# Rescheduling of the output projection, the second feed-forward and the query gate inside attention blocks 16 to 31

A Trainium2 kernel in raw Bass for eight cores, reviewed for correctness before it was run.

## The reference

~~~python
import numpy as np
import jax
import jax.numpy as jnp
def _softmax(x, axis=-1):
    return jax.nn.softmax(x, axis=axis)
def _gelu(x):
    return jax.nn.gelu(x, approximate=True)
def _silu(x):
    return jax.nn.silu(x)
def _sigmoid(x):
    return jax.nn.sigmoid(x)
def _layernorm(x, axis=-1, eps=1e-5):
    m = jnp.mean(x, axis=axis, keepdims=True)
    v = jnp.var(x, axis=axis, keepdims=True)
    return (x - m) / jnp.sqrt(v + eps)
def _scatter_add(tgt, idx, src, axis=0):
    return tgt.at[idx].add(src)
def _segment_sum(src, seg, n):
    return jax.ops.segment_sum(src, seg, n)
kernel_name = 'mk_hybrid_d1_jaxref_1024_7cc195'
def setup_inputs(seed: int = 0):
    np.random.seed(seed)
    _w = jnp.asarray
    def _L0_attn_a_setup():
        import jax, jax.numpy as jnp
        import numpy as np
        D = 1024
        def _bind(a, b):
            return jnp.fft.irfft(jnp.fft.rfft(a, axis=-1) * jnp.fft.rfft(b, axis=-1), n=a.shape[-1], axis=-1)
        def _unbind(s, q):
            return jnp.fft.irfft(jnp.fft.rfft(s, axis=-1) * jnp.conj(jnp.fft.rfft(q, axis=-1)), n=q.shape[-1], axis=-1)
        key = jax.random.key(seed)
        ks = jax.random.split(key, 7)
        scale = 1.0 / np.sqrt(D)
        x = jax.random.normal(ks[0], (4, 4096, D), dtype=jnp.float32)
        Wq = jax.random.normal(ks[1], (D, D), dtype=jnp.float32) * scale
        Wk = jax.random.normal(ks[2], (D, D), dtype=jnp.float32) * scale
        Wv = jax.random.normal(ks[3], (D, D), dtype=jnp.float32) * scale
        bq = jnp.zeros((D,), jnp.float32)
        bk = jnp.zeros((D,), jnp.float32)
        bv = jnp.zeros((D,), jnp.float32)
        return {'x': x, 'Wq': Wq, 'bq': bq, 'Wk': Wk, 'bk': bk, 'Wv': Wv, 'bv': bv}
    _L0_attn_a_in = _L0_attn_a_setup()
    def _L0_attn_b_setup():
        import jax, jax.numpy as jnp
        import numpy as np
        DIM = 1024
        HEADS = 16
        HEAD_DIM = DIM // HEADS
        THRESH = 0.29514
        SHARP = 15.0
        LN_EPS = 1e-05
        NORM_EPS = 1e-12
        def _l2norm(t):
            n = jnp.sqrt(jnp.sum(t * t, axis=-1, keepdims=True))
            return t / jnp.maximum(n, NORM_EPS)
        key = jax.random.key(seed)
        ks = jax.random.split(key, 8)
        s = 1.0 / np.sqrt(DIM)
        sg = 1.0 / np.sqrt(HEAD_DIM)
        return {'x': jax.random.normal(ks[0], (2, 2048, DIM), dtype=jnp.float32), 'Wq': jax.random.uniform(ks[1], (DIM, DIM), jnp.float32, -s, s), 'Wk': jax.random.uniform(ks[2], (DIM, DIM), jnp.float32, -s, s), 'Wv': jax.random.uniform(ks[3], (DIM, DIM), jnp.float32, -s, s), 'gq': jax.random.uniform(ks[4], (HEAD_DIM,), jnp.float32, -sg, sg), 'gk': jax.random.uniform(ks[5], (HEAD_DIM,), jnp.float32, -sg, sg), 'Wo': jax.random.uniform(ks[6], (DIM, DIM), jnp.float32, -s, s), 'bo': jax.random.uniform(ks[7], (DIM,), jnp.float32, -s, s), 'ln_w': jnp.ones((DIM,), jnp.float32), 'ln_b': jnp.zeros((DIM,), jnp.float32)}
    _L0_attn_b_in = _L0_attn_b_setup()
    def _L0_ffn_setup():
        import jax, jax.numpy as jnp
        import numpy as np
        TOP_K = 2
        key = jax.random.key(seed)
        k1, k2, k3, k4 = jax.random.split(key, 4)
        B_, S, D = (4, 8192, 1024)
        E, R = (8, 16)
        x = jax.random.normal(k1, (B_, S, D), dtype=jnp.float32)
        Wg = jax.random.normal(k2, (D, E), dtype=jnp.float32) * 0.02
        A = jax.random.normal(k3, (E, D, R), dtype=jnp.float32) * 0.02
        Bm = jax.random.normal(k4, (E, R, D), dtype=jnp.float32) * 0.02
        return {'x': x, 'Wg': Wg, 'A': A, 'B': Bm}
    _L0_ffn_in = _L0_ffn_setup()
    _d = {
        "L0_attn_a_x": _L0_attn_a_in["x"],
        "L0_attn_a_Wq": _L0_attn_a_in["Wq"],
        "L0_attn_a_bq": _L0_attn_a_in["bq"],
        "L0_attn_a_Wk": _L0_attn_a_in["Wk"],
        "L0_attn_a_bk": _L0_attn_a_in["bk"],
        "L0_attn_a_Wv": _L0_attn_a_in["Wv"],
        "L0_attn_a_bv": _L0_attn_a_in["bv"],
        "L0_attn_b_Wq": _L0_attn_b_in["Wq"],
        "L0_attn_b_Wk": _L0_attn_b_in["Wk"],
        "L0_attn_b_Wv": _L0_attn_b_in["Wv"],
        "L0_attn_b_gq": _L0_attn_b_in["gq"],
        "L0_attn_b_gk": _L0_attn_b_in["gk"],
        "L0_attn_b_Wo": _L0_attn_b_in["Wo"],
        "L0_attn_b_bo": _L0_attn_b_in["bo"],
        "L0_attn_b_ln_w": _L0_attn_b_in["ln_w"],
        "L0_attn_b_ln_b": _L0_attn_b_in["ln_b"],
        "L0_ffn_Wg": _L0_ffn_in["Wg"],
        "L0_ffn_A": _L0_ffn_in["A"],
        "L0_ffn_B": _L0_ffn_in["B"],
    }
    _x0 = _d["L0_attn_a_x"]
    _d["L0_attn_a_x"] = jax.random.normal(jax.random.fold_in(jax.random.key(seed), 1), (8, 2048, 1024), dtype=_x0.dtype)
    del _x0
    return _d
def reference(L0_attn_a_x, L0_attn_a_Wq, L0_attn_a_bq, L0_attn_a_Wk, L0_attn_a_bk, L0_attn_a_Wv, L0_attn_a_bv, L0_attn_b_Wq, L0_attn_b_Wk, L0_attn_b_Wv, L0_attn_b_gq, L0_attn_b_gk, L0_attn_b_Wo, L0_attn_b_bo, L0_attn_b_ln_w, L0_attn_b_ln_b, L0_ffn_Wg, L0_ffn_A, L0_ffn_B):
    def _L0_attn_a_ref(x, Wq, bq, Wk, bk, Wv, bv):
        import jax, jax.numpy as jnp
        import numpy as np
        D = 1024
        def _bind(a, b):
            return jnp.fft.irfft(jnp.fft.rfft(a, axis=-1) * jnp.fft.rfft(b, axis=-1), n=a.shape[-1], axis=-1)
        def _unbind(s, q):
            return jnp.fft.irfft(jnp.fft.rfft(s, axis=-1) * jnp.conj(jnp.fft.rfft(q, axis=-1)), n=q.shape[-1], axis=-1)
        q = jnp.einsum('bsd,de->bse', x, Wq) + bq
        k = jnp.einsum('bsd,de->bse', x, Wk) + bk
        v = jnp.einsum('bsd,de->bse', x, Wv) + bv
        x_k = _bind(k, v)
        s = jnp.sum(x_k, axis=1, keepdims=True)
        out = _unbind(s, q)
        return out
    def _L0_attn_b_ref(x, Wq, Wk, Wv, gq, gk, Wo, bo, ln_w, ln_b):
        import jax, jax.numpy as jnp
        import numpy as np
        DIM = 1024
        HEADS = 16
        HEAD_DIM = DIM // HEADS
        THRESH = 0.29514
        SHARP = 15.0
        LN_EPS = 1e-05
        NORM_EPS = 1e-12
        def _l2norm(t):
            n = jnp.sqrt(jnp.sum(t * t, axis=-1, keepdims=True))
            return t / jnp.maximum(n, NORM_EPS)
        B, T, D = x.shape
        mu = jnp.mean(x, axis=-1, keepdims=True)
        var = jnp.mean((x - mu) ** 2, axis=-1, keepdims=True)
        x_norm = (x - mu) / jnp.sqrt(var + LN_EPS) * ln_w + ln_b
        def split_heads(t):
            return t.reshape(B, T, HEADS, HEAD_DIM).transpose(0, 2, 1, 3)
        q = _l2norm(split_heads(x_norm @ Wq))
        k = _l2norm(split_heads(x_norm @ Wk))
        v = split_heads(x @ Wv)
        align = jnp.einsum('bhtd,bhsd->bhts', q, k)
        resonance = jax.nn.sigmoid((align - THRESH) * SHARP)
        gate_q = jnp.einsum('bhtd,d->bht', q, gq)
        gate_k = jnp.einsum('bhsd,d->bhs', k, gk)
        modulation = resonance * gate_q[..., :, None] * gate_k[..., None, :]
        collapse = jnp.einsum('bhts,bhsd->bhtd', modulation, v)
        collapse = collapse.transpose(0, 2, 1, 3).reshape(B, T, D)
        return collapse @ Wo + bo
    def _L0_ffn_ref(x, Wg, A, B):
        import jax, jax.numpy as jnp
        import numpy as np
        TOP_K = 2
        D = x.shape[-1]
        E = Wg.shape[-1]
        xs = x.reshape(-1, D)
        gate_logits = xs @ Wg
        topw, sel = jax.lax.top_k(gate_logits, TOP_K)
        topw = jax.nn.softmax(topw.astype(jnp.float32), axis=-1).astype(x.dtype)
        cw = jnp.sum(jax.nn.one_hot(sel, E, dtype=x.dtype) * topw[..., None], axis=1)
        h = jnp.einsum('td,edr->ter', xs, A)
        hw = h * cw[..., None]
        out = jnp.einsum('ter,erd->td', hw, B)
        return out.reshape(x.shape)
    x = L0_attn_a_x
    x = x + _L0_attn_a_ref(_layernorm(x, axis=-1), L0_attn_a_Wq, L0_attn_a_bq, L0_attn_a_Wk, L0_attn_a_bk, L0_attn_a_Wv, L0_attn_a_bv)
    x = x + _L0_ffn_ref(_layernorm(x, axis=-1), L0_ffn_Wg, L0_ffn_A, L0_ffn_B)
    x = x + _L0_attn_b_ref(_layernorm(x, axis=-1), L0_attn_b_Wq, L0_attn_b_Wk, L0_attn_b_Wv, L0_attn_b_gq, L0_attn_b_gk, L0_attn_b_Wo, L0_attn_b_bo, L0_attn_b_ln_w, L0_attn_b_ln_b)
    x = x + _L0_ffn_ref(_layernorm(x, axis=-1), L0_ffn_Wg, L0_ffn_A, L0_ffn_B)
    return x
~~~

## The kernel before

This version passed the check below.

Parts that the change does not touch are left out, as marked.

~~~python
from collections import namedtuple
import numpy as np
import concourse.bass as bass
import concourse.mybir as mybir
from concourse.bass_utils import run_bass_kernel_spmd
from concourse.ap import AP
F32 = mybir.dt.float32
BF16 = mybir.dt.bfloat16
AF = mybir.ActivationFunctionType
ALU = mybir.AluOpType
AX = mybir.AxisListType
D = 1024
DC = 8
H = 16
HP = 8
HD = 64
NE = 8
NR = 16
T = 2048
TC = 16
THRESH = 0.29514
SHARP = 15.0
EPS = 1e-5
AWN = NE * NR + NE
XS = 5
def Sems(nc, stage, names):
    return namedtuple(stage, names)(*[nc.alloc_semaphore(f"{stage}_{n}")
                                      for n in names.split()])
def build_core():
    nc = bass.Bass("TRN2", target_bir_lowering=False)
    dram = {"x": nc.dram_tensor("x", [T, D], F32, kind="ExternalInput")}
    for nm, shp in [("aWq", [D, D]), ("aWk", [D, D]), ("aWv", [D, D]),
# ... lines 33 to 37 left out
        dram[nm] = nc.dram_tensor(nm, shp, F32, kind="ExternalInput")
    dy = nc.dram_tensor("y", [T, D], F32, kind="ExternalOutput")
    dskew = nc.dram_tensor("skew", [128 * 2177], BF16, kind="Internal")
    ds3 = nc.dram_tensor("s3", [3 * D], BF16, kind="Internal")
    drn = nc.dram_tensor("rn", [24 * 4096], F32, kind="Internal")
    dxb1 = nc.dram_tensor("xb1", [T, D], F32, kind="Internal")
    def xrows(dt_, tc):
        return dt_.ap()[128 * tc:128 * (tc + 1), :]
    ones_row = nc.alloc_sbuf_tensor([1, 512], BF16)
    ones_col = nc.alloc_sbuf_tensor([128, 1], BF16)
    ident = nc.alloc_sbuf_tensor([128, 128], BF16)
    E2rep = nc.alloc_sbuf_tensor([128, 128], BF16)
    identf = nc.alloc_sbuf_tensor([128, 128], F32)
    lnwc = nc.alloc_sbuf_tensor([128, DC], F32)
    lnbc = nc.alloc_sbuf_tensor([128, DC], F32)
    lnbh = nc.alloc_sbuf_tensor([128, DC], BF16)
    qkb = nc.alloc_sbuf_tensor([128, 2 * DC], F32)
    mhalf = nc.alloc_sbuf_tensor([128, 1], F32)
    mvB = nc.alloc_sbuf_tensor([128, 2 * TC], F32)
    mvC = nc.alloc_sbuf_tensor([128, 2 * TC], F32)
    mvD = nc.alloc_sbuf_tensor([128, 2 * TC], F32)
    veps = nc.alloc_sbuf_tensor([128, TC], F32)
    rsB = nc.alloc_sbuf_tensor([128, TC], F32)
    nmB = nc.alloc_sbuf_tensor([128, TC], F32)
    rsD = nc.alloc_sbuf_tensor([128, TC], F32)
    nmD = nc.alloc_sbuf_tensor([128, TC], F32)
    w2C = nc.alloc_sbuf_tensor([128, 2 * TC], F32)
    r2C = nc.alloc_sbuf_tensor([128, 2 * TC], F32)
    nmC = nc.alloc_sbuf_tensor([128, TC], F32)
    swC = nc.alloc_sbuf_tensor([128, TC], F32)
    cfac = nc.alloc_sbuf_tensor([128, TC], F32)
    m8 = nc.alloc_sbuf_tensor([128, 2 * 8], F32)
    nsum = nc.alloc_sbuf_tensor([128, 2], F32)
    sg8 = nc.alloc_sbuf_tensor([128, 2 * 8], F32)
    cw8 = nc.alloc_sbuf_tensor([128, 2 * 8], F32)
    AW = nc.alloc_sbuf_tensor([128, DC * AWN], BF16)
    B_all = nc.alloc_sbuf_tensor([128, D], BF16)
    gq2rep = nc.alloc_sbuf_tensor([128, 128], BF16)
    E2C = nc.alloc_sbuf_tensor([128, 2], F32)
    E2b = nc.alloc_sbuf_tensor([128, 2], BF16)
    rr = nc.alloc_sbuf_tensor([128, 2 * 32], F32)
    graw = nc.alloc_sbuf_tensor([128, 32], F32)
    gat = nc.alloc_sbuf_tensor([128, 32], F32)
    rT = nc.alloc_sbuf_tensor([32, 2 * 128], F32)
    gk2 = nc.alloc_sbuf_tensor([128, 2], BF16)
    gcol = nc.alloc_sbuf_tensor([128, 2], F32)
    usumb = nc.alloc_sbuf_tensor([128, DC], BF16)
    bqcol = nc.alloc_sbuf_tensor([128, DC], BF16)
    ntok = nc.alloc_sbuf_tensor([1, 1], BF16)
    st6 = nc.alloc_sbuf_tensor([128, 2 * 12], F32)
    scf1 = nc.alloc_sbuf_tensor([128, 1024], F32)
    scb1 = nc.alloc_sbuf_tensor([128, 1024], BF16)
    xt = nc.alloc_sbuf_tensor([128, XS * 1024], F32)
    brow = nc.alloc_sbuf_tensor([1, D], BF16)
    Wb0 = nc.alloc_sbuf_tensor([128, DC * 1024], BF16)
    fmA = nc.alloc_sbuf_tensor([128, DC * T], BF16)
    act2 = nc.alloc_sbuf_tensor([128, TC * 1024], BF16)
    Wb1 = nc.alloc_sbuf_tensor([128, DC * 1024], BF16)
    act1 = nc.alloc_sbuf_tensor([128, TC * 1024], BF16)
    act3 = nc.alloc_sbuf_tensor([128, TC * 1024], BF16)
    colT = act2
    RB = AP(xt.ap().tensor, 0, [[XS * 1024, 128], [1, 2048]]).bitcast(BF16)
# ... lines 100 to 105 left out
    def salloc(shape, dt_):
        g_ = nc.sbuf_tensor(shape, dt_)
# ... lines 108 to 131 left out
    pA = nc.alloc_psum_tensor([128, 1024], F32)
    pB = nc.alloc_psum_tensor([128, 1024], F32)
    pP1 = nc.alloc_psum_tensor([128, 1024], F32)
    pP2 = nc.alloc_psum_tensor([128, 1024], F32)
# ... lines 136 to 144 left out
    SROW = ((pA, 0), (pB, 0), (pP1, 0), (pP2, 0), (pA, 0), (pA, 512), (pB, 0), (pB, 512))
# ... lines 146 to 161 left out
    def rotated(ic, nn):
        a = (512 * nn - 128 * ic) % 1024
        w = min(512, 1024 - a)
        return ((0, a, w),) if w == 512 else ((0, a, w), (w, 0, 512 - w))
    def block_at(b):
        if b < 16:
            hp, q = b // 2, b % 2
        else:
            hp, q = b % HP, 2 + (b - 16) // HP
        return hp, T * hp + 512 * q
    JOBS = [jb for hp in range(HP) for jb in (("K", hp), ("A", hp))]
    JOBS += [("B", hp) for hp in range(HP)]
    NJ = len(JOBS)
    CHUNKS = [(j, c) for j in range(NJ) for c in range(4 if JOBS[j][0] == "K" else 2)]
    NCH = len(CHUNKS)
    END = [sum(4 if kind == "K" else 2 for kind, _ in JOBS[:j + 1]) for j in range(NJ)]
    PRE = END[JOBS.index(("K", 2))]
    JPRE = 4
    def job_tiles(j):
        return 16 if JOBS[j][0] == "K" else 8
    def job_ended(n):
        return [j for j in range(JPRE, NJ) if END[j] == n]
    def chunk_dst(n):
        j, c = CHUNKS[n]
        kind, hp = JOBS[j]
        o = T * hp + 512 * c + (1024 if kind == "B" else 0)
        return (act3 if kind == "K" else act2)[:, o:o + 512]
    def chunk_bias(n):
        kind, hp = JOBS[CHUNKS[n][0]]
        return qkb[:, hp:hp + 1] if kind == "K" else qkb[:, DC + hp:DC + hp + 1]
    def chunk_sq(n):
        return sqb[:, 512 * (n % 8):512 * (n % 8) + 512]
    def chunk_ps(n):
        if n >= PRE:
            return pP2[:, 0:512]
        return psab(n // 2)[:, 512 * (n % 2):512 * (n % 2) + 512]
    def chunk_rb(n):
        j, c = CHUNKS[n]
        o = 512 * c + (0 if JOBS[j][0] == "K" else 2048)
        return Rb[:, o:o + 512]
    SUMMED = [JPRE + sum(5 * (END[j] - PRE) + 4 < i for j in range(JPRE, NJ))
              for i in range(TC * 32)]
    TURNED = [(i > 1) + (i > 3) + 2 + sum(5 * (END[j] - PRE + 3) + 1 < i
                                          for j in range(JPRE, NJ))
              for i in range(TC * 32)]
    SCALED = {0: 2, 4: 3, 8: 4, 12: 5, 16: 6}
    SCALED.update({2 * TC * hp: END[JOBS.index(("A", hp))] for hp in range(1, HP)})
    SCALED.update({TC * (2 * HP + hp): END[JOBS.index(("B", hp))] for hp in range(HP)})
    KIN = 12
    WO_STEPS = {3: (0, 1, 2), 4: (3, 4, 5), 5: (6,), 6: (7, 8),
                8: (0, 1), 9: (2, 3), 10: (4, 5), 11: (6, 7, 8)}
    def d_tp(k):
        return pTb[:, 1024:2048] if k < KIN else pEb[:, 0:1024]
    def d_h(k):
        return (pP2 if k < KIN else pP1)[:, 512:512 + AWN]
    def d_w(k):
        return (pTb if k < KIN else pEb)[:, 1536:1664]
    su = Sems(nc, "setup", "v id pool g gq0 gq1 gk0 gk1")
    wl = Sems(nc, "wload", "aWk aWv aWq abk abv bvb abq bWv bWo bbo")
    wf = Sems(nc, "wfold", "lw lb bb ld0 ld1 fold copy mm acc")
    fw = Sems(nc, "ffnw", "wg wa wb")
    lnA = Sems(nc, "lnA", "ld0 ld1 ld2 ld3 ld4 st rt app mm ev us")
    sg = Sems(nc, "gramS", "row left ea ev")
    gp = Sems(nc, "gramP", "mm ev lmm lev")
    gh = Sems(nc, "gramH", "mm ea ev wr")
    sk = Sems(nc, "skew", "rd mm ea ev s3 circ")
    wq = Sems(nc, "wqT", "mm ea ev")
    mp = Sems(nc, "mproj", "mm ev bmm bev")
    lnA_ld = (lnA.ld0, lnA.ld1, lnA.ld2, lnA.ld3, lnA.ld4)
    ao = Sems(nc, "aout", "mm ev ld0 ld1 ld2 ld3 ld4")
    FFSEM = "st rt app tp xe hm gd gs hw tw we om oe"
    ffB = Sems(nc, "ffB", FFSEM + " st0 st1 st2 st3 st4")
    lnC = Sems(nc, "lnC", "st rt app mm ev")
    bv = Sems(nc, "bv", "mm ev")
    pr = Sems(nc, "prep", "pj sq ce sp ss cl rt tr te wr rk rq nm vs")
    at = Sems(nc, "att", "al sg av gm ge ev")
    wo = Sems(nc, "wo", "mm ev")
    ffD = Sems(nc, "ffD", FFSEM + " ld0 ld1 ld2 ld3 st0 st1 st2 st3")
    ao_ld = (ao.ld0, ao.ld1, ao.ld2, ao.ld3, ao.ld4)
    ffB_st = (ffB.st0, ffB.st1, ffB.st2, ffB.st3, ffB.st4)
    ffD_ld = (ffD.ld0, ffD.ld1, ffD.ld2, ffD.ld3)
    ffD_st = (ffD.st0, ffD.st1, ffD.st2, ffD.st3)
    def xrow(k):
        return xt[:, 1024 * (k % XS):1024 * (k % XS) + 1024]
    def xdslot(k):
        return k % 3 if k < TC - 1 else 3
    def xdrow(k):
        return xrow(2 + k % 3) if k < TC - 1 else xrow(0)
    def half(buf, k, n=1024):
        return buf[:, n * (k % 2):n * (k % 2) + n]
    def pool_prog(g):
        n = 0
        def fence(instr):
            nonlocal n
            n += 1
            instr.then_inc(su.g, 1)
            g.wait_ge(su.g, n)
        ordered = 0
        def in_order(instr):
            nonlocal ordered
# ... lines 262 to 289 left out
        for k in range(TC):
            norm_root(lnA.st, lnA.rt, mvB, rsB, nmB, k)
            if k == 10:
                wload(Wb0, "aWv", wl.aWv)
            elif k == 13:
                wload(Wb1, "aWk", wl.aWk)
        wload(act3, "aWq", wl.aWq)
# ... lines 297 to 380 left out
        def job_root(j):
            m = 2 * job_tiles(j)
            g.wait_ge(pr.cl, j + 1)
            v_ = half(rr, j, 32)[:, 0:m]
            root = g.tensor_tensor(v_, v_, AP(mhalf.ap().tensor, 0, [[1, 128], [0, m]]),
# ... lines 386 to 403 left out
        def square(n):
            g.wait_ge(pr.ce, n - PRE + 1)
            g.wait_ge(pr.ss, CHUNKS[n - 8][0] + 1)
            g.tensor_tensor(chunk_sq(n), chunk_dst(n), chunk_dst(n), ALU.mult
                            ).then_inc(pr.sp, 1)
        for hp in range(JPRE // 2):
            job_root(2 * hp)
            job_root(2 * hp + 1)
            v_scale(hp)
        for n in range(PRE, NCH + 2):
            for j in job_ended(n - 1):
                job_root(j)
                if JOBS[j][0] == "A":
                    v_scale(JOBS[j][1])
            if n < NCH:
                square(n)
            if n == END[JOBS.index(("K", HP - 1))]:
# ... lines 421 to 425 left out
    SETUP_G = 15
    def sync_prog(y):
# ... lines 428 to 475 left out
        def load_x1(k):
            if k == TC - 1:
                y.wait_ge(at.av, 32 * TC)
            elif k >= 3:
                y.wait_ge(ffD_st[k % 3], 16 * (k // 3))
            else:
                y.wait_ge(ffB_st[2 + k], 48)
                y.wait_ge(pr.nm, NCH if k == 2 else END[JOBS.index(("K", HP - 1))])
            y.dma_start(out=xdrow(k), in_=xrows(dxb1, k)).then_inc(ffD_ld[xdslot(k)], 16)
        def store_y(k):
# ... lines 486 to 488 left out
        for j in range(2, XS):
            y.wait_ge(ffB_st[j], 48)
        for j in range(NJ):
            key, w = JOBS[j][0] == "K", 128 * job_tiles(j)
            y.wait_ge(pr.te, j + 1)
            y.dma_start(out=AP(drn, 4096 * j, [[128, 2 * job_tiles(j)], [1, 128]]),
                        in_=half(rT, j, 128)[0:2 * job_tiles(j), :]).then_inc(pr.wr, 16)
# ... lines 496 to 517 left out
    def tensor_prog(t):
# ... lines 519 to 535 left out
        def ffn_h(ff, k, ps):
# ... lines 537 to 539 left out
            mm.then_inc(ff.hm, 1)
        def ffn_tw(ff, k, ps):
            t.wait_ge(ff.hw, k + 1)
            t.transpose(ps, half(hwb, k, 128), ident[:]).then_inc(ff.tw, 1)
# ... lines 544 to 552 left out
        def s_mm(r, k):
            xa_ = act1[:, 1024 * k:1024 * (k + 1)]
            ps, w = s_psum(r), 1024 - 128 * r
            for a in range(0, w, 512):
                e = min(a + 512, w)
                mm = t.matmul(ps[:, a:e], xa_[:, 128 * r:128 * (r + 1)],
                              xa_[:, 128 * r + a:128 * r + e],
# ... lines 560 to 641 left out
        for j in range(DC):
            t.wait_ge(gp.ev, j + 1)
            for ic in range(DC):
                for nn in range(2):
                    for c, a, w in rotated(ic, nn):
                        t.matmul(pP1[:, 512 * nn + c:512 * nn + c + w],
                                 Wb1[:, 1024 * j + 128 * ic:1024 * j + 128 * (ic + 1)],
                                 prow(j)[:, a:a + w],
                                 start=(j == 0 and ic == 0), stop=False)
        t.wait_ge(wl.abk, 16)
        t.wait_ge(gp.lev, 1)
        for ic in range(DC):
            for nn in range(2):
                for c, a, w in rotated(ic, nn):
                    mm = t.matmul(pP1[:, 512 * nn + c:512 * nn + c + w],
                                  bkrow[0:1, 128 * ic:128 * (ic + 1)],
                                  plrow[0:1, a:a + w], start=False,
                                  stop=(ic == DC - 1 and c + w == 512))
        mm.then_inc(gh.mm, 1)
        t.wait_ge(wl.aWq, 16)
# ... lines 662 to 734 left out
        def chunk(n, part=range(DC)):
            kind, hp = JOBS[CHUNKS[n][0]]
            W_ = Wb1 if kind == "K" else Wb0
            if part[0] == 0:
                if n == 0:
                    t.wait_ge(wf.fold, 8)
                    t.wait_ge(ao.ev, TC)
                elif n == 2:
                    t.wait_ge(bv.ev, 2 * TC)
                    t.wait_ge(lnC.ev, TC)
                    t.wait_ge(wf.fold, 16)
                elif n > PRE:
                    t.wait_ge(pr.ce, n - PRE)
                elif 4 <= n < PRE:
                    t.wait_ge(pr.sq, n - 3)
            c = CHUNKS[n][1] + (2 if kind == "B" else 0)
            for dc in part:
                mm = (t.matmul if n < PRE else by_columns)(
                    chunk_ps(n), W_[:, 1024 * dc + 128 * hp:1024 * dc + 128 * (hp + 1)],
                    fmA[:, T * dc + 512 * c:T * dc + 512 * (c + 1)],
                    start=(dc == 0), stop=(dc == DC - 1))
            if part[-1] == DC - 1:
                mm.then_inc(pr.pj, 1)
        def bank_free(sums, turns, gates):
            t.wait_ge(pr.cl, sums)
            t.wait_ge(pr.te, turns)
            if gates:
                t.wait_ge(at.ge, gates)
        def job_sums(j, turns, gates):
# ... lines 764 to 768 left out
            else:
                bank_free(j, turns, gates)
            if END[j] <= PRE:
                t.wait_ge(pr.sq, END[j])
            else:
                t.wait_ge(pr.sp, END[j] - PRE)
            n0 = END[j] - job_tiles(j) // 4
            for tc in range(job_tiles(j)):
# ... lines 777 to 785 left out
        def job_turn(j, sums, gates):
            bank_free(sums, j, gates)
            t.wait_ge(pr.rt, j + 1)
            t.matmul(pP2[0:32, 640:768], half(rr, j, 32), identf[:], start=True, stop=True
# ... lines 790 to 795 left out
        for it in range(TC + 3):
# ... lines 797 to 811 left out
            if 2 <= it <= TC + 1:
                t.wait_ge(ffB.xe, min(it, TC))
                norm_tp(lnC.app, it - 2, xnb, lnC.mm, pTb)
            if 1 <= it <= TC:
                ffn_tw(ffB, it - 1, pW)
            if it >= 3:
                v_proj(it - 3, 1)
# ... lines 819 to 833 left out
        chunk(10)
        job_sums(2, 2, 0)
        chunk(11)
        chunk(12)
        job_sums(3, 2, 0)
        for n in range(13, PRE):
            chunk(n)
        def kq_step(i):
            m, r = i // 5, i % 5
            gates = (i + 4) // TC
            if i in (1, 3):
                job_turn(2 + i // 2, 4, gates)
            if r < 4 and PRE + m < NCH:
                chunk(PRE + m, range(2 * r, 2 * r + 2))
            if r == 4:
                for j in job_ended(PRE + m):
                    job_sums(j, TURNED[i], gates)
            if r == 1:
                for j in job_ended(PRE + m - 3):
                    job_turn(j, SUMMED[i], gates)
        def scores(i):
            b, sc = i // TC, i % TC
            hp, q0 = block_at(b)
            ps = psab(i)
            if i in SCALED:
                t.wait_ge(pr.nm, SCALED[i])
            for a in range(2):
                mm = t.matmul(ps[:, 512 * a:512 * (a + 1)],
                              act3[64 * a:64 * a + 64,
                                   T * hp + 128 * sc:T * hp + 128 * (sc + 1)],
                              act2[64 * a:64 * a + 64, q0:q0 + 512],
                              start=True, stop=True)
            mm.then_inc(at.al, 1)
        def key_sums(i):
            b, sc = i // TC, i % TC
            hp, _ = block_at(b)
            if sc == 0 and b >= 2:
                t.wait_ge(at.ev, b - 1)
            for a in range(2):
                mm = t.matmul(pP1[64 * a:64 * a + 64, 512 * (b % 2):512 * (b % 2) + 512],
                              act1[:, 1024 * sc + 128 * hp + 64 * a:
                                   1024 * sc + 128 * hp + 64 * (a + 1)],
                              RB[:, 1024 * (i % 4) + 512 * a:
                                 1024 * (i % 4) + 512 * (a + 1)],
                              start=(sc == 0), stop=(sc == TC - 1))
            mm.then_inc(at.av, 1)
        def gate_q(b):
            _, q0 = block_at(b)
            if b <= 2 * HP:
                bank_free(SUMMED[TC * b + 12], TURNED[TC * b + 12], b)
            else:
                t.wait_ge(at.ge, b)
            if b >= 17:
                t.wait_ge(ffD.we, min(b - 16, KIN))
            if b > 16 + KIN:
                t.wait_ge(ffD.oe, 2 * KIN)
            by_columns(pP2[:, 512:1024], gq2rep, act2[:, q0:q0 + 512],
                       start=True, stop=True).then_inc(at.gm, 1)
        def wo_mm(f, j, ps):
            tc, nn = f // 2, f % 2
            if j < HP:
                return (by_columns if tc < KIN else t.matmul)(
                    ps, colT[:, T * j + 128 * tc:T * j + 128 * (tc + 1)],
                    Wb1[:, 1024 * j + 512 * nn:1024 * j + 512 * (nn + 1)],
                    start=(j == 0), stop=False)
            return (by_columns if tc < KIN else t.matmul)(
                ps, ones_row[0:1, 0:128], brow[0:1, 512 * nn:512 * (nn + 1)],
                start=False, stop=True)
        t.wait_ge(ffB.oe, TC)
        t.wait_ge(pr.sq, PRE)
        for i in range(32 * TC + 2):
            if i >= 2:
                t.wait_ge(at.sg, i - 1)
            if i < 32 * TC:
                scores(i)
            if i >= 2 and (i - 2) % (2 * TC) == 0 and i < 2 * TC * HP:
                t.wait_ge(pr.vs, i // (2 * TC) + 1)
            if i >= 2:
                key_sums(i - 2)
            b, sc = i // TC, i % TC
            if sc == 11 and b < 32:
                gate_q(b)
            if b <= 16:
                kq_step(i)
            if b < 16 or b == 32:
                continue
            w, k = b - 16, b - 17
            if w < KIN and sc in (3, 8):
                f = 2 * w + (sc == 8)
                t.wait_ge(wo.ev, f)
                if sc == 3 and k >= 1:
                    t.wait_ge(ffD.oe, 2 * k)
                if sc == 3 and w == 0:
                    t.wait_ge(pr.ce, NCH - PRE)
                    t.wait_ge(at.ev, 16)
                    t.wait_ge(wl.bWo, 16)
                    t.wait_ge(wl.bbo, 16)
                if sc == 3 and w == 8:
                    t.wait_ge(at.ev, 24)
            if w < KIN and sc in WO_STEPS:
                for j in WO_STEPS[sc]:
                    mm = wo_mm(2 * w + (sc >= 8), j, pP2[:, 0:512])
                    if j == HP:
                        mm.then_inc(wo.mm, 1)
            if 0 <= k < KIN:
                if sc == 2:
                    if k >= 1:
                        t.wait_ge(ffD.oe, 2 * k)
                    t.wait_ge(at.ge, b)
                    norm_tp(ffD.app, k, xab, ffD.tp, d_tp(k))
                elif sc == 5:
                    t.wait_ge(ffD.xe, k + 1)
                    for dc in range(4):
                        ffn_h_mm(k, d_h(k), dc, by_columns)
                elif sc == 6:
                    for dc in range(4, DC):
                        mm = ffn_h_mm(k, d_h(k), dc, by_columns)
                    mm.then_inc(ffD.hm, 1)
                elif sc == 10:
                    ffn_tw(ffD, k, d_w(k))
                elif sc == 13:
                    t.wait_ge(ffD.we, k + 1)
                    t.wait_ge(wo.ev, 2 * min(w + 1, KIN))
                    ffn_o_mm(k, pP2[:, 0:512], 0, by_columns).then_inc(ffD.om, 1)
                elif sc == 14:
                    t.wait_ge(at.ge, b + 1)
                    ffn_o_mm(k, pP2[:, 512:1024], 1, by_columns).then_inc(ffD.om, 1)
        def wo_tile(w):
            for f in (2 * w, 2 * w + 1):
                if w >= KIN + 2:
                    t.wait_ge(wo.ev, f - 3)
                ps = psab(w)[:, 512 * (f % 2):512 * (f % 2) + 512]
                for j in range(HP):
                    wo_mm(f, j, ps)
                wo_mm(f, HP, ps).then_inc(wo.mm, 1)
        def tail_tp(k):
            if k > KIN:
                t.wait_ge(ffD.xe, k)
            norm_tp(ffD.app, k, xab, ffD.tp, d_tp(k))
        def tail_h(k):
            if k > KIN:
                t.wait_ge(ffD.we, k)
            ffn_h(ffD, k, d_h(k))
        def tail_o(k):
            t.wait_ge(ffD.we, k + 1)
            t.wait_ge(ffD.oe, 2 * k)
            for nn in range(2):
                ffn_o_mm(k, pP2[:, 512 * nn:512 * (nn + 1)], nn, t.matmul
                         ).then_inc(ffD.om, 1)
        t.wait_ge(at.sg, 32 * TC)
        t.wait_ge(at.ev, 32)
        t.wait_ge(at.ge, 32)
        wo_tile(12)
        wo_tile(13)
        tail_tp(12)
        wo_tile(14)
        tail_h(12)
        tail_tp(13)
        wo_tile(15)
        ffn_tw(ffD, 12, d_w(12))
        tail_o(12)
        for k in range(13, TC):
            tail_h(k)
            if k + 1 < TC:
                tail_tp(k + 1)
            ffn_tw(ffD, k, d_w(k))
            tail_o(k)
    def vector_prog(v):
        v.memset(ones_row[:], 1.0)
        v.memset(ntok[:], float(T))
        v.memset(ones_col[:], 1.0).then_inc(su.v, 1)
        def row_stats(xv, mv, k, sem):
            st = half(st6, k, 12)
            v.bn_stats(st[:, 0:6], xv[:, 0:512])
            v.bn_stats(st[:, 6:12], xv[:, 512:1024])
            v.drain()
            v.bn_aggr(mv[:, 2 * k:2 * k + 2], st).then_inc(sem, 1)
        def gate_top(ff, k, ps):
            v.wait_ge(ff.hm, k + 1)
            m = half(m8, k, 8)
# ... lines 1014 to 1081 left out
        for it in range(TC + 1):
# ... lines 1083 to 1087 left out
            if it >= 1:
                gate_top(ffB, it - 1, pH)
            if it < TC:
                v.drain()
# ... lines 1092 to 1105 left out
        def job_clamp(j):
# ... lines 1107 to 1114 left out
            v.tensor_scalar(AP(rr.ap().tensor, 32 * (j % 2), [[64, 128], [1, m], [m, 2]]),
                            pP2[:, 512:512 + 2 * m].rearrange("p (t a) -> p t a", a=2),
                            1e-24, None, ALU.max).then_inc(pr.cl, 1)
        def job_evict(j):
            v.wait_ge(pr.tr, j + 1)
            if j >= 2:
                v.wait_ge(pr.wr, 16 * (j - 1))
            v.tensor_copy(half(rT, j, 128), pP2[0:32, 640:768]).then_inc(pr.te, 1)
        def chunk_scale(n):
            j = CHUNKS[n][0]
# ... lines 1125 to 1133 left out
        def kq_step(i):
            m, r = i // 5, i % 5
            if r == 4 and PRE + m < NCH:
                v.wait_ge(pr.pj, PRE + m + 1)
                v.tensor_scalar(chunk_dst(PRE + m), pP2[:, 0:512], chunk_bias(PRE + m),
                                None, ALU.add).then_inc(pr.ce, 1)
            if r == 0:
                for j in job_ended(PRE + m - 1):
                    job_clamp(j)
            if i in (2, 4):
# ... lines 1144 to 1146 left out
            if r == 2:
                for j in job_ended(PRE + m - 3):
                    job_evict(j)
                for j in job_ended(PRE + m - 5):
                    job_scale(j)
        job_clamp(0)
# ... lines 1153 to 1159 left out
        def wo_add(f):
            w, nn = f // 2, f % 2
            ps = pP2[:, 0:512] if w < KIN else psab(w)[:, 512 * nn:512 * (nn + 1)]
            v.wait_ge(wo.mm, f + 1)
            if nn == 0:
                v.wait_ge(ffD_ld[xdslot(w)], 16 * (w // 3 + 1) if w < TC - 1 else 16)
            xv = xdrow(w)[:, 512 * nn:512 * (nn + 1)]
            v.tensor_tensor(xv, ps, xv, ALU.add).then_inc(wo.ev, 1)
        def d_apply(k):
            v.wait_ge(ffD.rt, k + 1)
            if k >= 2:
                v.wait_ge(ffD.tp, k - 1)
            v.tensor_scalar(half(xab, k), xdrow(k), mvD[:, 2 * k:2 * k + 1],
                            rsD[:, k:k + 1], ALU.subtract, ALU.mult).then_inc(ffD.app, 1)
        def d_tp_copy(k):
            v.wait_ge(ffD.tp, k + 1)
            if k >= 2:
                v.wait_ge(ffD.hm, k - 1)
            v.tensor_copy(half(xaT, k), d_tp(k)).then_inc(ffD.xe, 1)
        def d_add(k, nn):
            xv = xdrow(k)[:, 512 * nn:512 * (nn + 1)]
            v.wait_ge(ffD.om, 2 * k + nn + 1)
            v.tensor_tensor(xv, pP2[:, 512 * nn:512 * (nn + 1)], xv, ALU.add
                            ).then_inc(ffD.oe, 1)
        def gated_sums(b):
            _, o = block_at(b)
            v.wait_ge(at.av, TC * (b + 1))
            v.drain()
            v.tensor_tensor(colT[:, o:o + 512], pP1[:, 512 * (b % 2):512 * (b % 2) + 512],
                            gqs, ALU.mult).then_inc(at.ev, 1)
            v.drain()
        for i in range(16 * TC):
            b, sc = i // TC, i % TC
            if sc == 2 and b >= 1:
                gated_sums(b - 1)
            if sc == 12:
                v.wait_ge(at.gm, b + 1)
                v.tensor_copy(gqs, pP2[:, 512:1024]).then_inc(at.ge, 1)
            kq_step(i)
        for b in range(16, 32):
            w, k = b - 16, b - 17
            if b == 16:
                for i in range(16 * TC, 16 * TC + 5):
                    kq_step(i)
            if 0 <= k < KIN:
                d_apply(k)
            if b >= 1:
                gated_sums(b - 1)
            if 0 <= k < KIN:
                d_tp_copy(k)
                gate_top(ffD, k, d_h(k))
            if 0 <= w < KIN:
                wo_add(2 * w)
            if b == 16:
                for i in range(16 * TC + 5, 17 * TC):
                    kq_step(i)
            if 0 <= k < KIN:
                gate_apply(ffD, k, d_h(k))
                gate_tp(ffD, k, d_w(k), 2)
            v.wait_ge(at.gm, b + 1)
            v.tensor_copy(gqs, pP2[:, 512:1024]).then_inc(at.ge, 1)
            if 0 <= w < KIN:
                wo_add(2 * w + 1)
                v.drain()
                row_stats(xdrow(w), mvD, w, ffD.st)
            if 0 <= k < KIN:
                d_add(k, 0)
                d_add(k, 1)
        gated_sums(31)
        def wo_tile(w):
            wo_add(2 * w)
            wo_add(2 * w + 1)
        def tile_stats(w):
            v.drain()
            row_stats(xdrow(w), mvD, w, ffD.st)
        wo_tile(12)
        tile_stats(12)
        wo_tile(13)
        tile_stats(13)
        wo_tile(14)
        gate_top(ffD, 12, d_h(12))
        tile_stats(14)
        gate_apply(ffD, 12, d_h(12))
        wo_tile(15)
        gate_tp(ffD, 12, d_w(12), 2)
        tile_stats(15)
        d_add(12, 0)
        d_add(12, 1)
        for k in range(13, TC):
            gate_top(ffD, k, d_h(k))
            gate_apply(ffD, k, d_h(k))
            gate_tp(ffD, k, d_w(k), 2)
            d_add(k, 0)
            d_add(k, 1)
    def scalar_prog(s):
        def row_apply(ff_rt, k, xv, buf, free, rs_, nm_, app):
            s.wait_ge(ff_rt, k + 1)
            if k >= 2:
                s.wait_ge(free, k - 1)
            s.activation(half(buf, k), xv, AF.Identity, bias=nm_, scale=rs_
                         ).then_inc(app, 1)
        def row_tp(ff, k, ps):
            s.wait_ge(ff.tp, k + 1)
# ... lines 1263 to 1305 left out
        for i in range(DC):
            evict(act2[:, 1024 * i:1024 * (i + 1)], psab(i)[:], mp.mm, i + 1, mp.ev)
        def v_evict(k, nn):
            s.wait_ge(bv.mm, 2 * k + nn + 1)
            s.activation(act1[:, 1024 * k + 512 * nn:1024 * k + 512 * (nn + 1)],
                         pB[:, 512 * nn:512 * (nn + 1)], AF.Copy,
                         scale=cfac[:, k:k + 1]).then_inc(bv.ev, 1)
        for it in range(TC + 3):
            if 1 <= it <= TC:
                row_tp(ffB, it - 1, pTb[:, 0:1024])
            if 2 <= it <= TC + 1:
                k = it - 2
                row_apply(lnC.rt, k, xrow(k), xnb, lnC.mm, r2C[:, 2 * k:2 * k + 1],
                          nmC[:, k:k + 1], lnC.app)
            if 1 <= it <= TC:
                gate_sig(ffB, it - 1, pH)
            if it >= 3:
                v_evict(it - 3, 0)
            if 2 <= it <= TC + 1:
                k = it - 2
                s.wait_ge(lnC.mm, k + 1)
                s.activation(AP(fmA.ap().tensor, 128 * k,
                                [[DC * T, 128], [T, 8], [1, 128]]),
                             pTb[:, 0:1024].rearrange("p (j q) -> p j q", j=8),
                             AF.Copy).then_inc(lnC.ev, 1)
            if it < TC:
                row_apply(ffB.rt, it, xrow(it), xab, ffB.tp, rsB[:, it:it + 1],
                          nmB[:, it:it + 1], ffB.app)
            if it >= 3:
                v_evict(it - 3, 1)
        s.wait_ge(wf.acc, 2 * DC)
        for n in range(PRE):
            s.wait_ge(pr.pj, n + 1)
            if n >= 8:
                s.wait_ge(pr.ss, CHUNKS[n - 8][0] + 1)
            s.activation(chunk_dst(n), chunk_ps(n), AF.Identity, bias=chunk_bias(n))
            s.activation(chunk_sq(n), chunk_ps(n), AF.Square, bias=chunk_bias(n)
                         ).then_inc(pr.sq, 1)
        s.wait_ge(lnC.app, TC)
        s.wait_ge(ffB.st0, 64)
        s.wait_ge(ffB.st1, 48)
        for i in range(32 * TC):
            s.wait_ge(at.al, i + 1)
            if i >= 4:
                s.wait_ge(at.av, i - 3)
            s.activation(RB[:, 1024 * (i % 4):1024 * (i % 4) + 1024], psab(i)[:],
                         AF.Sigmoid, bias=-THRESH * SHARP, scale=SHARP
                         ).then_inc(at.sg, 1)
            b, sc = i // TC, i % TC
            if sc == 8 and 17 <= b < 17 + KIN:
                gate_sig(ffD, b - 17, d_h(b - 17))
        def d_apply(k):
            row_apply(ffD.rt, k, xdrow(k), xab, ffD.tp, rsD[:, k:k + 1], nmD[:, k:k + 1],
                      ffD.app)
        d_apply(12)
        for k in range(12, TC):
            row_tp(ffD, k, d_tp(k))
            if k + 1 < TC:
                d_apply(k + 1)
            gate_sig(ffD, k, d_h(k))
    with nc.Block() as block:
        @block.tensor
        def _(t):
            tensor_prog(t)
        @block.vector
        def _(v):
            vector_prog(v)
        @block.scalar
        def _(s):
            scalar_prog(s)
        @block.gpsimd
        def _(g):
            pool_prog(g)
        @block.sync
        def _(y):
            sync_prog(y)
    return nc
_IN_MAP = [
    ("x", "L0_attn_a_x"),
    ("aWq", "L0_attn_a_Wq"), ("aWk", "L0_attn_a_Wk"), ("aWv", "L0_attn_a_Wv"),
    ("abq", "L0_attn_a_bq"), ("abk", "L0_attn_a_bk"), ("abv", "L0_attn_a_bv"),
    ("bWq", "L0_attn_b_Wq"), ("bWk", "L0_attn_b_Wk"), ("bWv", "L0_attn_b_Wv"),
    ("bWo", "L0_attn_b_Wo"), ("bgq", "L0_attn_b_gq"), ("bgk", "L0_attn_b_gk"),
    ("bbo", "L0_attn_b_bo"), ("blnw", "L0_attn_b_ln_w"),
    ("blnb", "L0_attn_b_ln_b"),
    ("fWg", "L0_ffn_Wg"), ("fA", "L0_ffn_A"), ("fB", "L0_ffn_B"),
]
def kernel(**inputs):
    B = inputs["L0_attn_a_x"].shape[0]
    nc = build_core()
    in_maps = []
    for b in range(B):
        m = {}
        for knm, inm in _IN_MAP:
            a = np.ascontiguousarray(np.asarray(inputs[inm], dtype=np.float32))
            if knm == "x":
                a = np.ascontiguousarray(a[b])
            m[knm] = a
        in_maps.append(m)
# ... lines 1405 to 1407 left out
~~~

## The change

The change spreads the PE work that rides along with attention blocks 16 to 31 more evenly over each block's sixteen steps. The first output-projection half starts at step 1 where its inputs are already known to be ready, and at step 3 for the two tiles that depend on fresh columns. The feed-forward transpose, gating matmuls and output matmuls each move about one step later, and the query gate of these blocks moves from step 11 to step 12. The vector and scalar programs are reordered to match, so that `wo_add(2 * w)` frees its bank earlier.

~~~diff
--- before.py
+++ after.py
@@ -207,10 +207,11 @@
     SCALED = {0: 2, 4: 3, 8: 4, 12: 5, 16: 6}
     SCALED.update({2 * TC * hp: END[JOBS.index(("A", hp))] for hp in range(1, HP)})
     SCALED.update({TC * (2 * HP + hp): END[JOBS.index(("B", hp))] for hp in range(HP)})
     KIN = 12
-    WO_STEPS = {3: (0, 1, 2), 4: (3, 4, 5), 5: (6,), 6: (7, 8),
-                8: (0, 1), 9: (2, 3), 10: (4, 5), 11: (6, 7, 8)}
+    WO_A = {1: (0, 1), 2: (2,), 4: (3, 4), 5: (5, 6), 6: (7, 8)}
+    WO_A_NEW = {3: (0,), 4: (1, 2), 5: (3, 4, 5), 6: (6, 7, 8)}
+    WO_B = {8: (0, 1), 9: (2, 3), 10: (4, 5), 11: (6,), 12: (7, 8)}
     def d_tp(k):
         return pTb[:, 1024:2048] if k < KIN else pEb[:, 0:1024]
     def d_h(k):
         return (pP2 if k < KIN else pP1)[:, 512:512 + AWN]
@@ -879,9 +880,9 @@
             mm.then_inc(at.av, 1)
         def gate_q(b):
             _, q0 = block_at(b)
             if b <= 2 * HP:
-                bank_free(SUMMED[TC * b + 12], TURNED[TC * b + 12], b)
+                bank_free(SUMMED[TC * b + 13], TURNED[TC * b + 13], b)
             else:
                 t.wait_ge(at.ge, b)
             if b >= 17:
                 t.wait_ge(ffD.we, min(b - 16, KIN))
@@ -910,53 +911,58 @@
                 t.wait_ge(pr.vs, i // (2 * TC) + 1)
             if i >= 2:
                 key_sums(i - 2)
             b, sc = i // TC, i % TC
-            if sc == 11 and b < 32:
+            if sc == 11 and b < 16:
                 gate_q(b)
             if b <= 16:
                 kq_step(i)
             if b < 16 or b == 32:
                 continue
             w, k = b - 16, b - 17
-            if w < KIN and sc in (3, 8):
+            wo_a = WO_A_NEW if w % 8 == 0 else WO_A
+            if w < KIN and sc in (min(wo_a), 8):
                 f = 2 * w + (sc == 8)
                 t.wait_ge(wo.ev, f)
-                if sc == 3 and k >= 1:
+                if sc < 8 and k >= 1:
                     t.wait_ge(ffD.oe, 2 * k)
-                if sc == 3 and w == 0:
-                    t.wait_ge(pr.ce, NCH - PRE)
+                if sc < 8 and w == 0:
                     t.wait_ge(at.ev, 16)
                     t.wait_ge(wl.bWo, 16)
                     t.wait_ge(wl.bbo, 16)
-                if sc == 3 and w == 8:
+                    t.wait_ge(pr.ce, NCH - PRE)
+                    t.wait_ge(pr.cl, NJ)
+                    t.wait_ge(pr.te, NJ)
+                if sc < 8 and w == 8:
                     t.wait_ge(at.ev, 24)
-            if w < KIN and sc in WO_STEPS:
-                for j in WO_STEPS[sc]:
+            if sc == 11 and 0 <= k < KIN:
+                ffn_tw(ffD, k, d_w(k))
+            wo_steps = wo_a if sc < 8 else WO_B
+            if w < KIN and sc in wo_steps:
+                for j in wo_steps[sc]:
                     mm = wo_mm(2 * w + (sc >= 8), j, pP2[:, 0:512])
                     if j == HP:
                         mm.then_inc(wo.mm, 1)
+            if sc == 12:
+                gate_q(b)
             if 0 <= k < KIN:
-                if sc == 2:
+                if sc == 3:
                     if k >= 1:
                         t.wait_ge(ffD.oe, 2 * k)
                     t.wait_ge(at.ge, b)
                     norm_tp(ffD.app, k, xab, ffD.tp, d_tp(k))
-                elif sc == 5:
+                elif sc == 6:
                     t.wait_ge(ffD.xe, k + 1)
                     for dc in range(4):
                         ffn_h_mm(k, d_h(k), dc, by_columns)
-                elif sc == 6:
+                elif sc == 7:
                     for dc in range(4, DC):
                         mm = ffn_h_mm(k, d_h(k), dc, by_columns)
                     mm.then_inc(ffD.hm, 1)
-                elif sc == 10:
-                    ffn_tw(ffD, k, d_w(k))
-                elif sc == 13:
+                elif sc == 14:
                     t.wait_ge(ffD.we, k + 1)
                     t.wait_ge(wo.ev, 2 * min(w + 1, KIN))
                     ffn_o_mm(k, pP2[:, 0:512], 0, by_columns).then_inc(ffD.om, 1)
-                elif sc == 14:
                     t.wait_ge(at.ge, b + 1)
                     ffn_o_mm(k, pP2[:, 512:1024], 1, by_columns).then_inc(ffD.om, 1)
         def wo_tile(w):
             for f in (2 * w, 2 * w + 1):
@@ -1206,11 +1212,12 @@
             if b >= 1:
                 gated_sums(b - 1)
             if 0 <= k < KIN:
                 d_tp_copy(k)
-                gate_top(ffD, k, d_h(k))
             if 0 <= w < KIN:
                 wo_add(2 * w)
+            if 0 <= k < KIN:
+                gate_top(ffD, k, d_h(k))
             if b == 16:
                 for i in range(16 * TC + 5, 17 * TC):
                     kq_step(i)
             if 0 <= k < KIN:
@@ -1351,9 +1358,9 @@
             s.activation(RB[:, 1024 * (i % 4):1024 * (i % 4) + 1024], psab(i)[:],
                          AF.Sigmoid, bias=-THRESH * SHARP, scale=SHARP
                          ).then_inc(at.sg, 1)
             b, sc = i // TC, i % TC
-            if sc == 8 and 17 <= b < 17 + KIN:
+            if sc == 9 and 17 <= b < 17 + KIN:
                 gate_sig(ffD, b - 17, d_h(b - 17))
         def d_apply(k):
             row_apply(ffD.rt, k, xdrow(k), xab, ffD.tp, rsD[:, k:k + 1], nmD[:, k:k + 1],
                       ffD.app)
~~~

## The check

The check is the build for the chip, then a run in the instruction-level simulator with its race detector on. The run must end, and the outputs must be finite and agree with the reference within bounds. The ways it can end:

A. it passes
B. a data race: two accesses to the same memory (SBUF, PSUM or DRAM) that nothing orders, a PSUM bank conflict among them
C. a semaphore race: a wait that different increments can meet, or an increment or clear that is not ordered with a wait and can change what the wait sees
D. deadlock or hang: instructions wait on each other for ever, whether the build finds the cycle, the simulator stops, or the run times out
E. NaN or inf turns up in an output or on the way
F. wrong values: finite, but they differ from the reference by more than the check allows
G. a read of memory that was never written or still holds another tile's data, or an access out of bounds
H. the build refuses the kernel: no space, an operand or instruction that the hardware rules do not allow, or a check of the builder such as low-precision accumulation
I. the chip stops the program with an error

## The review, before the run

**Least trusted: `gate_q` and its table lookups.** The query gate now has two call sites. Blocks 16 to 31 call it at `sc == 12`, after `kq_step(i)`. Blocks 0 to 15 still call it under `if sc == 11 and b < 16`, before `kq_step(i)`. The wait inside moved for both: `bank_free(SUMMED[TC * b + 13], TURNED[TC * b + 13], b)` covers every block up to 16.

`SUMMED[i]` counts jobs whose sums are issued at a step strictly below `i`. For a call ahead of `kq_step(16b + 11)`, index `16b + 13` also counts sums issued at steps `16b + 11` and `16b + 12`. PE reaches both only after the gate.

The numbers:
- END runs K0 4, A0 6, K1 10, A1 12, K2 16, A2 18, K3 22, A3 24, and so on. `PRE` is 16.
- Sums are issued at `5 * (END - 16) + 4`: steps 4, 14, 34, 44, 64, 74, 94, 104, 124, …, 204, …, 244.
- Turns come 12 steps later, at 16, 26, 46, 56, ….
- All these steps are even, so the old index (one extra step, `16b + 11`, odd) never hit one. The new index also includes `16b + 12`, which is even: 12, 28, 44, ….

Blocks 0 and 1 gain nothing from the new index (steps 12 and 28). Block 2 does: `16*2 + 12 = 44` is the sums step of A3, job 7. At i = 43 PE evaluates `SUMMED[45] = 4 + 4 = 8` and runs `t.wait_ge(pr.cl, 8)`. The old `SUMMED[44]` was 7.

Who raises `pr.cl` to 8:
- It is vector's `job_clamp(7)`, called where `job_ended(PRE + m - 1)` gives END 24, so m = 9 and i = 45.
- The vector loop first stops at i = 44 (`sc == 12`, b = 2) on `v.wait_ge(at.gm, b + 1)`. That needs at.gm 3, which `gate_q(2)` itself raises.
- Vector has then done four early clamps plus those at i = 5, 15 and 35, so `pr.cl` is 7.
- The sums that job 7 would clamp also sit behind the blocked gate on PE, in `kq_step(44)`.

PE waits for vector and vector waits for PE. Scalar then waits for scores 44, and the pool engine's later job root waits for the same clamp. Nothing else increments `pr.cl`. The same coincidence recurs at steps 124 (b = 7) and 204 (b = 12). For b = 16 the new index is harmless, because all sums and turns are issued by step 256.

**Checked in the later blocks, which the run does not reach:**
- Bank 6 (`pP2[:, 0:512]`): each projection half waits `wo.ev, f`, and the first also waits `ffD.oe, 2 * k`. `ffn_o_mm` waits `wo.ev, 2 * min(w + 1, KIN)`. Safe.
- Bank 7: transpose at 3, `ffn_h` at 6 and 7, `ffn_tw` at 11, gate at 12, output at 14. These are ordered by `at.ge`, `ffD.oe`, `ffD.xe`, `ffD.hw`, `ffD.we` and `at.ge, b + 1`. Safe.
- `colT`: tiles 0 and 8 wait `at.ev` 16 and 24 at step 3. The tiles starting at step 1 rely on those earlier waits. Safe.
- `WO_A`, `WO_A_NEW` and `WO_B` each list 0 to 8 once and in order, so the accumulation flags and the `wo.mm` counts hold.
- Vector runs `wo_add(2 * w)` before `gate_top`; PE issues that half by step 6 and `hm` at step 7, so there is no cycle. Scalar's `gate_sig` after step 9 makes no cycle with the step-11 `ffn_tw`: `ffn_tw` needs it through `ffD.hw`, but `gate_sig` needs from PE only work issued before step 11 (`hm` at step 7 and the scores up to step 9).
- Tile 0's added waits `pr.cl, NJ` and `pr.te, NJ` come at step 259, after the last turn at 256. Vector reaches those evictions without needing the projection.

Shapes, dtypes and numerics are unchanged. The early blocks differ from the passing version only in this wait, so no race or wrong value should appear first.

Chances: A 2, B 1, C 1, D 94, E 0.5, F 0.5, G 0.5, H 0.3, I 0.2.

Forecast: D.

## The result

The version deadlocked.

~~~text
DeadlockException: Deadlock detected!
simulate(): machine quiescent with 5 timeline(s) still parked — deadlock:
  core 0 I-10102: parked on SemWait { wait: SyncWait { sync_type: semaphore, id: 212, ant_name: Some("att_al"), wait_mode: sem_ge_imm, wait_value: Some(45), wait_reg: None }, receive_overhead_ns: 4 }
  core 0 I-12103: parked on SemWait { wait: SyncWait { sync_type: semaphore, id: 200, ant_name: Some("prep_ce"), wait_mode: sem_ge_imm, wait_value: Some(9), wait_reg: None }, receive_overhead_ns: 8 }
  core 0 I-12576: parked on SemWait { wait: SyncWait { sync_type: semaphore, id: 206, ant_name: Some("prep_te"), wait_mode: sem_ge_imm, wait_value: Some(7), wait_reg: None }, receive_overhead_ns: 0 }
  core 0 I-3172: parked on SemWait { wait: SyncWait { sync_type: semaphore, id: 203, ant_name: Some("prep_cl"), wait_mode: sem_ge_imm, wait_value: Some(8), wait_reg: None }, receive_overhead_ns: 12 }
  core 0 I-8591: parked on SemWait { wait: SyncWait { sync_type: semaphore, id: 215, ant_name: Some("att_gm"), wait_mode: sem_ge_imm, wait_value: Some(3), wait_reg: None }, receive_overhead_ns: 11 }
  Core 0: PE waits for DVE, DVE waits for PE.
  Core 0: PE is stuck at I-3172 (EventSemaphore, just before kernel.py:529): prep_cl (Sem203) is 7 and must be >= 8. DVE I-8597 (TensorScalarPtr, kernel.py:1121) would add 1, but comes 6 instructions after I-8591, where DVE is stuck; 16 more instructions would add to it.
  Core 0: DVE is stuck at I-8591 (EventSemaphore, just before kernel.py:1203): att_gm (Sem215) is 2 and must be >= 3. PE I-3176 (Matmult, kernel.py:529) would add 1, but comes 4 instructions after I-3172, where PE is stuck; 29 more instructions would add to it.
  Core 0: ACT is stuck at I-10102 (EventSemaphore, just before kernel.py:1358): att_al (Sem212) is 44 and must be >= 45. PE I-3183 (Matmult, kernel.py:862) would add 1, but comes 11 instructions after I-3172, where PE is stuck; 467 more instructions would add to it.
  Core 0: PL is stuck at I-12103 (EventSemaphore, just before kernel.py:408): prep_ce (Sem200) is 8 and must be >= 9. DVE I-8594 (TensorScalarPtr, kernel.py:1144) would add 1, but comes 3 instructions after I-8591, where DVE is stuck; 39 more instructions would add to it.
  Core 0: SP is stuck at I-12576 (EventSemaphore, just before kernel.py:495): prep_te (Sem206) is 6 and must be >= 7. DVE I-8600 (TensorCopy, kernel.py:1128) would add 1, but comes 9 instructions after I-8591, where DVE is stuck; 17 more instructions would add to it.
~~~

## The repair

A later version passed the same check. Against the failing version:

~~~diff
--- before.py
+++ after.py
@@ -875,19 +875,20 @@
                               act1[:, 1024 * sc + 128 * hp + 64 * a:
                                    1024 * sc + 128 * hp + 64 * (a + 1)],
                               RB[:, 1024 * (i % 4) + 512 * a:
                                  1024 * (i % 4) + 512 * (a + 1)],
                               start=(sc == 0), stop=(sc == TC - 1))
             mm.then_inc(at.av, 1)
         def gate_q(b):
             _, q0 = block_at(b)
             if b <= 2 * HP:
-                bank_free(SUMMED[TC * b + 13], TURNED[TC * b + 13], b)
+                e = TC * b + (12 if b < 16 else 13)
+                bank_free(SUMMED[e], TURNED[e], b)
             else:
                 t.wait_ge(at.ge, b)
             if b >= 17:
                 t.wait_ge(ffD.we, min(b - 16, KIN))
             if b > 16 + KIN:
                 t.wait_ge(ffD.oe, 2 * KIN)
             by_columns(pP2[:, 512:1024], gq2rep, act2[:, q0:q0 + 512],
                        start=True, stop=True).then_inc(at.gm, 1)
         def wo_mm(f, j, ps):
~~~

## Why

**The lines.** The change gives `gate_q` two call sites. Blocks 0 to 15 keep the old one, `if sc == 11 and b < 16:`, before `kq_step(i)`. Blocks 16 to 31 get a new one, `if sc == 12:`, after `kq_step(i)`. The wait inside serves both and was raised by one step: `bank_free(SUMMED[TC * b + 13], TURNED[TC * b + 13], b)`. For the blocks that did not move, the index is now one step too far.

**The arithmetic.** `SUMMED[i]` counts the four jobs summed before the loop and the jobs whose sums PE issues at a step below `i`. Those steps are `5 * (END[j] - PRE) + 4` with `PRE` 16. The job ends from job 4 on are 16, 18, 22, 24, …, so sums fall at steps 4, 14, 34, 44, ….

A gate called before `kq_step(16b + 11)` can rely only on steps up to 16b + 10. Index 16b + 12 also counts step 16b + 11. That step is odd, and no sums or turn step from job 4 on is odd, so the old value was exact. Index 16b + 13 also counts step 16b + 12. In block 2 that is step 44, the sums of job 7, so `SUMMED[45]` is 8 where `SUMMED[44]` was 7.

**Order on each engine.**
- PE, at i = 43: `t.wait_ge(pr.cl, sums)` with 8 (I-3172), then the gate matmul that raises `at.gm` (I-3176), then `scores(44)` (I-3183), and later `kq_step(44)` with the sums of job 7.
- DVE, at i = 44: `v.wait_ge(at.gm, b + 1)` with 3 (I-8591), then the copy that raises `at.ge`, then the chunk add of `kq_step(44)` (I-8594), then at i = 45 `job_clamp(7)` (I-8597).

PE's wait precedes the gate that DVE waits for. DVE's wait precedes the clamp that PE waits for. Neither can move.

The message confirms the trip. `at.al` is 44, which is scores 0 to 43. `at.gm` is 2 with 29 increments beyond the next, which makes 32 gates. `pr.cl` is 7 with 16 beyond the next, which makes 24 jobs.

**The other three follow.**
- ACT waits for `scores(44)`.
- The pool engine waits in `square(24)` for the ninth `pr.ce`, raised in DVE's `kq_step(44)`.
- SP waits for the seventh `pr.te`, raised by `job_evict(6)` at i = 47.

**More of the same.** Sums also fall on a 16b + 12 step in blocks 7 (124) and 12 (204). Turns fall at 16, 26, 46, 56, 76, …, and hit it in block 4 (76) and block 14 (236) through `TURNED`. By the same reasoning these would stop too (not run).

**The repair.** `e = TC * b + (12 if b < 16 else 13)` with `bank_free(SUMMED[e], TURNED[e], b)` returns blocks 0 to 15 to the index of the version that passed. It is a cure: PE no longer asks for a clamp of sums it has yet to issue, and still waits for every sums and turn step before the gate. For block 16 the choice of 13 changes nothing. The last sums are at step 244 and the last turn at 256, so indices 268 and 269 give the same counts.

The rest of the rescheduling is kept by the repair, and the later version passed. What the evidence leaves open is the individual stops in blocks 4, 7, 12 and 14, since the run ended in block 2.

## On a chip

It would hang on a chip too: the cycle lies in the waits and increments of the program itself, and the waits, the gate matmul and the clamp stay in program order on their engines. The Trainium skill's page on debugging hangs names an unsatisfiable set of semaphore waits as a cause; the outcome on hardware was not run.

## The review in hindsight

The forecast was right, and so was the place. The deciding step was to set the call site against the index: "At i = 43 PE evaluates `SUMMED[45] = 4 + 4 = 8` and runs `t.wait_ge(pr.cl, 8)`", followed by vector's stop at i = 44 before `job_clamp(7)` at i = 45. The tool shows exactly those values, 7 against 8 and 2 against 3.

Two details fall short. The review listed the turn steps but reported coincidences for the sums alone: it named blocks 7 and 12 and missed blocks 4 (step 76) and 14 (step 236), where `TURNED` is the table that is one too high. For the pool engine it names a later job root, which does wait for the same clamp, but in program order `square(24)` comes first, and its `g.wait_ge(pr.ce, n - PRE + 1)` is where the pool engine stopped. SP's wait on `pr.te` was not mentioned. None of this alters the outcome.

## What to carry to other kernels

When a wait value comes from a table indexed by the step, check the index against every call site: the value must count no event that depends on an instruction the waiting engine issues after that call, and must still count every event the reuse needs. If a change moves a call for some trips only, recompute the wait for the trips that stayed. An index one too high can hide while no event falls on the extra step, so list the event steps from each table and look for the first trip where they meet.
